# A change to a kernel

A Trainium2 kernel in raw Bass. Each change is traced through the code before it is run; then its result is given, and at the end why.

## The inputs

From the reference program:

~~~python
kernel_name = 'mk_perceiver_d1_seqx_r2_8ba40d'
~~~

The reference program's inputs, by name, type and shape:

~~~text
x: float32 [1, 256, 512]
ctx_1024: float32 [1, 25088, 512]
L0_xattn_w_q: float32 [512, 512]
L0_xattn_w_k: float32 [512, 512]
L0_xattn_w_v: float32 [512, 512]
L0_xattn_w_o: float32 [512, 512]
L0_attn_Wq_down: float32 [512, 1024]
L0_attn_Wk_down: float32 [512, 1024]
L0_attn_Wv_down: float32 [512, 1024]
L0_attn_Wq_up_c: float32 [64, 16]
L0_attn_Wq_up_e: float32 [64, 16]
L0_attn_Wk_up_c: float32 [64, 16]
L0_attn_Wk_up_e: float32 [64, 16]
L0_attn_Wv_up: float32 [64, 32]
L0_attn_Wc: float32 [512, 512]
L0_ffn_clip_x: float32 [1]
L0_ffn_clip_down: float32 [1]
L0_ffn_w_gate: float32 [1408, 512]
L0_ffn_w_up: float32 [1408, 512]
L0_ffn_w_down: float32 [512, 1408]
~~~

## The kernel

This version passes the check below. Parts that the changes do not touch are left out, as marked.

~~~python
from contextlib import ExitStack
import concourse.bass as bass
from concourse import mybir
F32 = mybir.dt.float32
F32R = mybir.dt.float32r
BF16 = mybir.dt.bfloat16
ALU = mybir.AluOpType
ACT = mybir.ActivationFunctionType
AX = mybir.AxisListType
P = 128
D = 512
T = 256
H = 16
DH = D // H
C = D // P
QT = T // P
BK = 512
KT = BK // P
HG = H // C
HP = 2 * HG
STEPS = HP * QT
ROWS = 3 * DH
L = 64
I = 1408
IT = I // P
HIDDEN_PARTS = ((0, 3), (3, 7), (7, IT))
QMAX = 127.0
ROUND = 1.5 * 2 ** 23
EPS = 1e-5
WEIGHT_STEPS = 7
FAR = 3.0e38
def need(engine, semaphore, value):
    if not isinstance(value, int) or value > 0:
        engine.wait_ge(semaphore, value)
def perceiver_layer(nc, x, ctx, wq, wk, wv, wo, wq_down, wk_down, wv_down, wq_up_c, wq_up_e, wk_up_c, wk_up_e,
                    wv_up, wc, clip_x, clip_down, w_gate_up, w_down, identity, cos, sin, mask, turned_dram,
                    rows_dram, inverse_dram, integers_dram, scales_dram, out):
    NB = ctx.shape[0]
    HALVES = 2 * NB
    ROUNDS = (2, (HALVES - 3) // 4)
    LAST = HALVES + 2
    with ExitStack() as stack:
        def sem(name):
            return stack.enter_context(nc.semaphore(name))
        def psum(name):
            return stack.enter_context(nc.psum_tensor(name, [P, 2, 512], F32))
        place = [(nc.sbuf_base + 31) // 32 * 32]
        def sb(name, shape, dtype, at=None):
            size = 1
            for n in shape[1:]:
                size *= n
            size = (size * (2 if dtype == BF16 else 4) + 31) // 32 * 32
            if at is None:
                at = place[0]
                place[0] += size
            return nc.alloc_sbuf_tensor_at(name, shape, dtype, offset=at)
        ident = sb("ident", [P, P], F32)
        small = sb("small", [P, 128], F32)
# ... lines 59 to 100 left out
        spot = [wk_at]
        def over(name, shape, dtype=F32, at=None):
            size = 4 if dtype == F32 else 2
            for n in shape[1:]:
                size *= n
            if at is None:
                at = spot[0]
                spot[0] += size
            return sb(name, shape, dtype, at=at)
        wo_sb = over("wo_sb", [P, C, D])
        down_at = spot[0]
        v_down_at = probs_at + 6 * C * I
        down_sb = [over("down_sb0", [P, C, H * L]), over("down_sb1", [P, C, H * L]),
                   over("down_sb2", [P, C, H * L], at=v_down_at)]
        gate_t = over("gate_t", [P, C, I], BF16)
        wc_sb = over("wc_sb", [P, C, D])
        up_sb = [over(f"up_sb{i}", [P, 2 * DH]) for i in range(3)]
        turn_sb = [over(f"turn_sb{i}", [P, 2 * DH]) for i in range(2)]
        cos_sb = over("cos_sb", [P, T])
        sin_sb = over("sin_sb", [P, T])
        mask_sb = over("mask_sb", [P, QT, T])
        ident_bf = over("ident_bf", [P, P], BF16)
        assert spot[0] <= k_hi_at
        spot[0] = k_hi_at
        x1 = over("x1", [P, QT, D])
        rot_plain = over("rot_plain", [P, C, T])
        rot_turned = over("rot_turned", [P, C, T], at=spot[0])
        normed1 = over("normed1", [P, QT, D])
        normed1_t = over("normed1_t", [P, C, T])
        silu = over("silu", [P, IT, T], at=spot[0])
        hidden = over("hidden", [P, IT, T], at=spot[0] + 4 * IT * T)
        latent = [over(f"latent{i}", [P, H // 2, T]) for i in range(3)]
        assert 8 * IT * T <= 12 * (H // 2) * T and spot[0] <= probs_at
        q_masked = over("q_masked", [P, HG, C, T], at=down_at)
        spot[0] = down_at + 16384
        y_t = over("y_t", [P, C, T])
        masked = [over(f"masked{i}", [P, QT, T]) for i in range(2)]
        att = [over(f"att{i}", [P, QT, T]) for i in range(2)]
        att_t = [over(f"att_t{i}", [P, QT, T]) for i in range(2)]
        k_t = over("k_t", [P, C, T], at=o_acc_at)
        v_nat = over("v_nat", [P, QT, D], at=o_acc_at + 4096)
        spot[0] = probs_at
        down_raw = over("down_raw", [P, C, I])
        down_q = over("down_q", [P, C, I], BF16)
        spot[0] = v_down_at + 4 * C * H * L
        assert spot[0] >= k_stack_at + 4 * H * BK
# ... lines 147 to 157 left out
        ps_proj = psum("ps_proj")
        ps_tile = psum("ps_tile")
        ps_unit = psum("ps_unit")
        ps_out = psum("ps_out")
# ... lines 162 to 226 left out
        blocks_turned = sem("blocks_turned")
        attended_projected = sem("attended_projected")
        x1_made = sem("x1_made")
        normed1_made = sem("normed1_made")
        normed1_turned = sem("normed1_turned")
        normed1_t_made = sem("normed1_t_made")
        latent_projected = sem("latent_projected")
        latent_made = sem("latent_made")
        q_masked_zeroed = sem("q_masked_zeroed")
        up_projected = sem("up_projected")
        rotated = sem("rotated")
        v_up_projected = sem("v_up_projected")
        v_nat_made = sem("v_nat_made")
        head_scored = sem("head_scored")
        head_masked = sem("head_masked")
        head_maxed = sem("head_maxed")
        head_exped = sem("head_exped")
        head_inverted = sem("head_inverted")
        head_normed = sem("head_normed")
        head_turned = sem("head_turned")
        head_t_made = sem("head_t_made")
        att_t_zeroed = sem("att_t_zeroed")
        head_used = sem("head_used")
        y_made = sem("y_made")
# ... lines 251 to 277 left out
        def halves(engine, body):
            for h in range(4 * ROUNDS[0]):
                body(h, h % 4, h // 4)
            with engine.Fori(*ROUNDS) as m:
                for r in range(4):
                    body(4 * m + r, r, m)
            for h in range(4 * ROUNDS[1], LAST + 1):
                body(h, h % 4, h // 4)
# ... lines 286 to 288 left out
        def turn_groups():
            groups = []
            for turn in turns:
                last = groups[-1] if groups else []
                if last and len(last) < 8 and last[0][1] is turn[1] and last[0][3] == turn[3]:
                    last.append(turn)
                else:
                    groups.append([turn])
            return groups
        TURNS = len(turn_groups())
        GATE_TURNS = sum(group[0][0] is gate_q for group in turn_groups())
        EARLY_TURNS = 3 * GATE_TURNS // 2
        def gate_turn(h, s):
            n = STEPS * (h - HALVES - 1) + s - STEPS // 2 if isinstance(h, int) else -1
            return n // 3 if n >= 0 and n % 3 == 0 and n // 3 < GATE_TURNS else None
        def turn_source(n):
            return turn_banks[n % 2][:, 0:P * len(turn_groups()[n])]
        def turn_target(n):
            _, dst, t, c = turn_groups()[n][0]
            return dst[:, c, P * t:P * (t + len(turn_groups()[n]))]
        def latent_banks(i):
            return (ps_unit, ps_out) if i == 1 else (ps_proj, ps_tile)
        def head_bank(h):
            return (ps_proj, ps_tile)[h % 4 // 2][:, h % 2, :]
        def head_stats(h, what, t):
            at = 32 + 8 * (h % 2) + 2 * what + t
            return small[:, at:at + 1]
        def hidden_bank(it):
            return (ps_proj, ps_tile)[it % 4 // 2]
        def weight_round(m):
            return not isinstance(m, int) or 1 <= m <= 2 * IT
        def in_range(h, first, last):
            return not isinstance(h, int) or first <= h <= last
        def stacked_count(r, m, back):
            return 3 * HG // 2 * 16 * (m + (r - back) // 4 + 1)
        @block.sync
        def _(sync):
            sync.dma_start(tokens[:], x).then_inc(tokens_landed, 16)
            sync.dma_start(ident[:], identity).then_inc(tokens_landed, 16)
            sync.dma_start(wk_raw[:], wk).then_inc(wk_landed, 16)
            sync.dma_start(ctx_raw[:], ctx[0]).then_inc(ctx_landed, 16)
# ... lines 330 to 333 left out
            for r, part in enumerate((q_hi, q_lo, q_hi)):
                for j in range(HG):
                    sync.dma_start(q_stack[DH * r:DH * (r + 1), j::HG, :].bitcast(F32),
                                   part[DH * j:DH * (j + 1), :, :].bitcast(F32)).then_inc(q_stacked, 16)
            def spread_row(rows, chunk, landed):
                sync.dma_start(
                    alpha_cols[:, chunk, :],
                    bass.AP(tensor=rows.tensor, offset=chunk * HG * T, ap=[[T, HG], [0, DH], [1, T]])
                ).then_inc(landed, 16)
            def half(h, r, m):
# ... lines 344 to 375 left out
                if in_range(h, 0, HALVES - 1):
                    need(sync, unit_scored, STEPS * (h - 3))
                    sync.wait_ge(k_hi_made, 2 * h + 2)
                    for row, part in ((0, k_hi), (1, k_hi), (2, k_lo)):
                        if row == 2:
                            sync.wait_ge(k_lo_made, 2 * h + 2)
                        for j in range(HG):
                            sync.dma_start(
                                k_stack[r // 2][DH * row:DH * (row + 1), HP * eta + j:HP * (eta + 1):HG, :]
                                .bitcast(F32), part[DH * j:DH * (j + 1), :, :].bitcast(F32)).then_inc(k_stacked[j // 2][r], 16)
                if in_range(h, 2, HALVES + 1):
                    done = h - 2
# ... lines 388 to 425 left out
            sync.dma_start(scales_dram.rearrange("c p -> p c"), small[:, 86:86 + C],
                           allow_slow_non_contiguous=True).then_inc(down_scales_stored, 16)
            sync.wait_ge(down_scales_stored, 16)
            sync.dma_start(down_scale_row[:], scales_dram.rearrange("c p -> (c p)").partition_broadcast(P)
# ... lines 430 to 436 left out
        def _(pool):
            nc.gpsimd.memset(o_acc[:], 0.0).then_inc(zeroed, 1)
            pool.wait_ge(zeroed, 1)
            nc.gpsimd.memset(k_stack[0][ROWS:ROWS + 2, :, :].bitcast(F32), 1.0).then_inc(ones_made, 1)
            def split_low(blk, parity, c):
                pool.wait_ge(ctx_hi_made, C * blk + c + 1)
                need(pool, v_projected, KT * (blk - 1))
                nc.gpsimd.tensor_tensor(ctx_lo[parity][:, c, :], ctx_raw[:, c, :],
                                        ctx_hi[parity][:, c, :].bitcast(F32), ALU.subtract
                                        ).then_inc(ctx_lo_made, 1)
            pool.wait_ge(ones_made, 1)
            for c in range(C):
                split_low(0, 0, c)
            pool.wait_ge(w_lo_made, 2)
            pool.wait_ge(q_projected, 1)
            pool.wait_ge(ctx_lo_made, C)
            nc.gpsimd.memset(k_stack[1][ROWS:ROWS + 2, :, :].bitcast(F32), 1.0).then_inc(ones_made, 1)
            pool.wait_ge(ones_made, 2)
            def half(h, r, m):
                for a in range(2):
                    if in_range(h, 3, LAST):
                        group = 2 * (h - 3) + a
                        chunk = 2 * ((r + 1) % 2) + a
                        pool.wait_ge(alpha_landed[(r + 1) % 2], 32 * (2 * m + (r - 3) // 2 + 1))
                        need(pool, out_added, group - 3)
                        if isinstance(h, int) and h == 3 and a == 0:
                            pool.wait_ge(zeroed, 1)
                        nc.gpsimd.tensor_tensor(o_acc[:, chunk, :], o_acc[:, chunk, :],
                                                alpha_cols[:, chunk, :], ALU.mult).then_inc(out_scaled, 1)
                if r % 2 == 1 and in_range(h, 1, HALVES - 3):
                    for c in range(C):
                        split_low(2 * m + r // 2 + 1, (r // 2 + 1) % 2, c)
            halves(pool, half)
            for i in range(2):
                pool.wait_ge(row_amax_made, i + 1)
                nc.gpsimd.partition_all_reduce(small[:, 22 + i:23 + i], small[:, 20 + i:21 + i], P,
                                               bass.bass_isa.ReduceOp.max).then_inc(amax_made, 1)
        @block.scalar
        def _(act):
            act.wait_ge(root_asked, 1)
            nc.scalar.activation(small[:, 4:6], small[:, 2:4], ACT.Sqrt).then_inc(root_taken, 1)
            def half(h, r, m):
                if r == 3 and weight_round(m):
                    act.wait_ge(weight_steps, WEIGHT_STEPS * m)
                    nc.scalar.dma_start(integers_dram[m - 1], weight_int[:]).then_inc(weight_stored, 16)
                for s in range(STEPS):
                    if in_range(h, 3, LAST):
                        unit = STEPS * (h - 3) + s
                        pair = (STEPS // 2) * (h - 3) + s // 2
                        act.wait_ge(unit_scored, unit + 1)
                        need(act, pair_used, pair - 3)
                        nc.scalar.activation(probs[:, (s // 2) % KT, s % 2, :], ps_unit[:, s % 2, :],
                                             ACT.Exp).then_inc(unit_exped, 1)
                    if in_range(h, 1, HALVES):
                        tile = STEPS * (h - 1) + s
                        eta = (r - 1) % 2
                        act.wait_ge(tile_maxed, tile + 1)
                        if s == 0:
                            need(act, sums_updated, h - 2)
# ... lines 496 to 498 left out
                    if s == 1 and in_range(h, 2, HALVES + 1):
                        act.wait_ge(diffs_made, h - 1)
                        need(act, stats_turned, h - 2)
                        need(act, sums_scaled, 2 * (h - 2))
                        nc.scalar.activation(stats[:, 4:6, :], diffs[:], ACT.Exp).then_inc(diffs_exped, 1)
            halves(act, half)
            def move_turns(first, last):
                for n in range(first, last):
                    act.wait_ge(ffn_turned, n + 1)
                    nc.scalar.copy(turn_target(GATE_TURNS + n), turn_source(GATE_TURNS + n)
                                   ).then_inc(ffn_t_made, 1)
            move_turns(0, 1)
            act.wait_ge(root_asked, 2)
            nc.scalar.activation(small[:, 4:6], small[:, 2:4], ACT.Sqrt).then_inc(root_taken, 1)
            move_turns(1, EARLY_TURNS - GATE_TURNS)
            for i in range(3):
                for j, bank in enumerate(latent_banks(i)):
                    act.wait_ge(latent_projected, 2 * i + j + 1)
                    nc.scalar.copy(latent[i][:, 4 * j:4 * j + 4, :].rearrange("p c t -> p (c t)"),
                                   bank[:].rearrange("p b n -> p (b n)")).then_inc(latent_made, 1)
            act.wait_ge(clip_asked, 1)
            nc.scalar.activation(small[:, 18:20], small[:, 16:18], ACT.Exp, scale=-1.0).then_inc(clip_exped, 1)
            act.wait_ge(v_up_projected, 1)
            nc.scalar.copy(v_nat[:], ps_out[:]).then_inc(v_nat_made, 1)
            for h in range(H + 1):
                if h < H:
                    for t in range(QT):
                        act.wait_ge(head_maxed, h + 1)
                        need(act, head_turned, h - 1)
                        nc.scalar.activation(att[h % 2][:, t, :], masked[h % 2][:, t, :], ACT.Exp,
                                             bias=head_stats(h, 0, t), accum_out=head_stats(h, 1, t)
                                             ).then_inc(head_exped, 1)
                if h > 0:
                    act.wait_ge(head_turned, h)
                    need(act, head_used, h - 2)
                    b = (h - 1) % 2
                    nc.scalar.copy(att_t[b][:, 0, :], ps_unit[:, b, 0:T]).then_inc(head_t_made, 1)
                    nc.scalar.copy(att_t[b][:, 1, P:T], ps_unit[:, b, T:T + P]).then_inc(head_t_made, 1)
            move_turns(EARLY_TURNS - GATE_TURNS, EARLY_TURNS - GATE_TURNS + 3)
            act.wait_ge(root_asked, 3)
            nc.scalar.activation(small[:, 4:6], small[:, 2:4], ACT.Sqrt).then_inc(root_taken, 1)
            move_turns(EARLY_TURNS - GATE_TURNS + 3, TURNS - GATE_TURNS)
            act.wait_ge(scales_made, 1)
            for it in range(IT):
                act.wait_ge(ffn_up_projected, it + 1)
                nc.scalar.activation(silu[:, it, :], hidden_bank(it)[:, it % 2, 0:T], ACT.Silu,
                                     scale=small[:, 64 + it:65 + it]).then_inc(silu_made, 1)
        @block.vector
        def _(dve):
            steps = [0]
            def own(instruction):
                steps[0] += 1
                instruction.then_inc(chain, 1)
                dve.wait_ge(chain, steps[0])
            def split_high(blk, parity, c):
                dve.wait_ge(ctx_landed, 16 * (blk + 1))
                need(dve, v_projected, KT * (blk - 1))
                nc.vector.tensor_copy(ctx_hi[parity][:, c, :], ctx_raw[:, c, :]).then_inc(ctx_hi_made, 1)
            def own_all(instructions):
                for instruction in instructions:
                    steps[0] += 1
                    instruction.then_inc(chain, 1)
                dve.wait_ge(chain, steps[0])
            def layer_norm(source, result, count, add=None):
                variance, root, new = small[:, 2:4], small[:, 4:6], small[:, 6:8]
                parts, moments = small[:, 110:122], small[:, 122:126]
# ... lines 565 to 570 left out
                own_all([nc.vector.bn_aggr(moments[:, 2 * t:2 * (t + 1)], parts[:, 6 * t:6 * (t + 1)])
                         for t in range(QT)])
                nc.vector.tensor_scalar(variance, moments[:, 1:4:2], EPS, None, ALU.add).then_inc(root_asked, 1)
                dve.wait_ge(root_taken, count)
                own(nc.vector.reciprocal(new, root))
# ... lines 576 to 588 left out
            for raw, landed, hi, lo, i in ((wk_raw, wk_landed, wk_hi, wk_lo, 0),
# ... lines 590 to 595 left out
                if i == 0:
# ... lines 597 to 599 left out
                    nc.vector.tensor_copy(normed_t[:].rearrange("p c t -> p (c t)"),
                                          ps_unit[:].rearrange("p b n -> p (b n)")).then_inc(normed_t_made, 1)
            dve.wait_ge(q_projected, 1)
            nc.vector.tensor_scalar(q_nat[:].rearrange("p c t -> p (c t)"),
# ... lines 604 to 610 left out
            def move_y(chunk):
                dve.wait_ge(head_used, HG * (chunk + 1))
                nc.vector.tensor_copy(y_t[:, chunk, :], ps_out[:, chunk % 2, 0:T]).then_inc(y_made, 1)
            def to_integers(result, scratch, values, inverse):
                own(nc.vector.tensor_scalar(scratch, values, inverse, QMAX, ALU.mult, ALU.min))
                own(nc.vector.tensor_scalar(scratch, scratch, -QMAX - 1.0, ROUND, ALU.max, ALU.add))
                own(nc.vector.tensor_scalar(result, scratch, ROUND, None, ALU.subtract))
            def quantise_rows(raw, result, tiles, at, done):
                scale = small[:, at:at + tiles]
                own(nc.vector.tensor_reduce(scale, raw[:], AX.X, ALU.max, apply_absolute_value=True))
                own(nc.vector.tensor_scalar(scale, scale, 1.0 / QMAX, None, ALU.mult))
                own(nc.vector.reciprocal(small[:, 100:100 + tiles], scale))
                for t in range(tiles):
                    own(nc.vector.tensor_scalar(raw[:, t, :], raw[:, t, :], small[:, 100 + t:101 + t], QMAX,
                                                ALU.mult, ALU.min))
                own(nc.vector.tensor_scalar(raw[:], raw[:], -QMAX - 1.0, ROUND, ALU.max, ALU.add))
                own(nc.vector.tensor_scalar(result[:], raw[:], ROUND, None, ALU.subtract))
                nc.vector.engine_nop().then_inc(done, 1)
            def scale_of(i):
                dve.wait_ge(amax_made, i + 1)
                scale = small[:, 24 + i:25 + i]
                own(nc.vector.tensor_tensor(scale, small[:, 18 + i:19 + i], small[:, 22 + i:23 + i], ALU.mult))
                own(nc.vector.tensor_scalar(scale, scale, 1.0 / QMAX, None, ALU.mult))
                own(nc.vector.reciprocal(small[:, 26 + i:27 + i], scale))
            def k_high(h, r, m, a):
                dve.wait_ge(k_projected, 2 * h + a + 1)
                for late in range(2):
                    need(dve, k_stacked[late][(r - 1) % 4], stacked_count(r, m, 1))
                nc.vector.tensor_copy(k_hi[:, a, :], ps_proj[:, a, :]).then_inc(k_hi_made, 1)
            def k_low(h, a):
                dve.wait_ge(k_hi_made, 2 * h + a + 1)
                nc.vector.tensor_tensor(k_lo[:, a, :], ps_proj[:, a, :], k_hi[:, a, :].bitcast(F32),
                                        ALU.subtract).then_inc(k_lo_made, 1)
            def v_copy(h, r, m, a):
                dve.wait_ge(v_projected, 2 * h + a + 1)
                need(dve, pair_used, STEPS * (2 * m + r // 2 - 1))
                nc.vector.tensor_copy(v_sb[r // 2 % 2][:, 2 * (r % 2) + a, :], ps_proj[:, a, :]
                                      ).then_inc(v_made, 1)
            def add_out(group, chunk):
                dve.wait_ge(pair_used, KT * (group + 1))
                dve.wait_ge(out_scaled, group + 1)
                nc.vector.tensor_tensor(o_acc[:, chunk, :], o_acc[:, chunk, :],
                                        ps_out[:, chunk % 2, 0:T], ALU.add).then_inc(out_added, 1)
            def half(h, r, m):
                eta = r % 2
                done = h - 2
                now, before = (r // 2 + 1) % 2, r // 2
                for s in range(STEPS):
                    if in_range(h, 1, HALVES):
                        tile = STEPS * (h - 1) + s
                        dve.wait_ge(tile_scored, tile + 1)
                        nc.vector.tensor_reduce(block_neg_max[:, (r - 1) % 2, s:s + 1], ps_tile[:, s % 2, :],
                                                AX.X, ALU.max, negate=True).then_inc(tile_maxed, 1)
                    if s in (4, 8) and in_range(h, 0, HALVES - 1):
                        k_high(h, r, m, s // 4 - 1)
# ... lines 666 to 695 left out
                    if s == 6 and in_range(h, 2, HALVES + 1):
                        dve.wait_ge(tile_summed, STEPS * (h - 1))
                        need(dve, sums_updated, done)
                        nc.vector.tensor_tensor(sum_parts[:, 0, :], row_sum[:, eta, :], stats[:, 4, :],
                                                ALU.mult).then_inc(sums_scaled, 1)
                        nc.vector.tensor_tensor(sum_parts[:, 1, :], block_sum[:, eta, :], stats[:, 5, :],
                                                ALU.mult).then_inc(sums_scaled, 1)
                        dve.wait_ge(sums_scaled, 2 * (done + 1))
                        nc.vector.tensor_tensor(row_sum[:, eta, :], sum_parts[:, 0, :], sum_parts[:, 1, :],
                                                ALU.add).then_inc(sums_updated, 1)
                    if s == 8 and isinstance(h, int) and h == HALVES + 1:
                        dve.wait_ge(sums_updated, HALVES)
# ... lines 708 to 711 left out
                    if s == 2 and isinstance(h, int) and h == HALVES + 1:
                        dve.wait_ge(v_projected, 2 * HALVES)
                        own_all([nc.vector.memset(w[:], 0.0) for w in up_sb + turn_sb])
                        nc.vector.engine_nop().then_inc(blocks_zeroed, 1)
                        nc.vector.tensor_copy(ident_bf[:], ident[:]).then_inc(ident_bf_made, 1)
                    n = gate_turn(h, s - 1)
                    if n is not None:
# ... lines 719 to 751 left out
            dve.wait_ge(out_added, 2 * HALVES)
            nc.vector.tensor_tensor(o_acc[:], o_acc[:], alpha_cols[:], ALU.mult).then_inc(out_divided, 1)
            def residual(projected):
                def add(t):
                    dve.wait_ge(projected, t + 1)
                    own(nc.vector.tensor_tensor(x1[:, t, :], x1[:, t, :], ps_proj[:, t, :], ALU.add))
                return add
            dve.wait_ge(x_again, 16)
            layer_norm(x1, normed1, 2, residual(attended_projected))
            nc.vector.engine_nop().then_inc(normed1_made, 1)
            dve.wait_ge(normed1_turned, 1)
            nc.vector.tensor_copy(normed1_t[:].rearrange("p c t -> p (c t)"),
                                  ps_unit[:].rearrange("p b n -> p (b n)")).then_inc(normed1_t_made, 1)
            dve.wait_ge(attn_landed, 16 * 16)
            for w, turned in zip(up_sb, turn_sb):
                for k in range(2):
                    rows, e = slice(L * k, L * (k + 1)), DH * k + DH // 2
                    own(nc.vector.tensor_scalar(turned[rows, e:e + DH // 2:2], w[rows, e + 1:e + DH // 2:2], -1.0,
                                                None, ALU.mult))
                    own(nc.vector.tensor_copy(turned[rows, e + 1:e + DH // 2:2], w[rows, e:e + DH // 2:2]))
            nc.vector.engine_nop().then_inc(blocks_turned, 1)
            dve.wait_ge(ffn_landed, 16 * 3)
            quantise_rows(down_raw, down_q, C, 86, down_quantised)
            nc.vector.engine_nop().then_inc(clip_asked, 1)
            dve.wait_ge(clip_exped, 1)
            own(nc.vector.tensor_scalar(small[:, 18:20], small[:, 18:20], 1.0, None, ALU.add))
            own(nc.vector.reciprocal(small[:, 18:20], small[:, 18:20]))
            dve.wait_ge(latent_projected, 2)
            own(nc.vector.memset(q_masked[:], 0.0))
            dve.wait_ge(latent_projected, 4)
            for b in range(2):
                own(nc.vector.memset(att_t[b][:, 1, 0:P], 0.0))
            for i, scale in ((0, DH ** -0.5), (1, 1.0)):
                plain, turned = (ps_unit, ps_out) if i == 0 else (ps_proj, ps_tile)
                dve.wait_ge(up_projected, i + 1)
                for c in range(C):
                    nc.vector.scalar_tensor_tensor(rot_plain[:, c, :], plain[:, c // 2, T * (c % 2):T * (c % 2 + 1)],
                                                   scale, cos_sb[:], ALU.mult, ALU.mult)
                for c in range(C):
                    last = nc.vector.scalar_tensor_tensor(rot_turned[:, c, :],
                                                          turned[:, c // 2, T * (c % 2):T * (c % 2 + 1)],
                                                          scale, sin_sb[:], ALU.mult, ALU.mult)
                own(last)
                if i == 0:
                    for j in range(HG):
                        rows = slice(DH * j, DH * (j + 1))
                        last = nc.vector.tensor_tensor(q_masked[rows, j, :, :], rot_plain[rows, :, :],
                                                       rot_turned[rows, :, :], ALU.add)
                    last.then_inc(rotated, 1)
                    dve.wait_ge(rotated, 1)
                else:
                    nc.vector.tensor_tensor(k_t[:], rot_plain[:], rot_turned[:], ALU.add).then_inc(rotated, 1)
            for h in range(H + 1):
                if h < H:
                    b = h % 2
                    dve.wait_ge(head_scored, h + 1)
                    need(dve, head_exped, 2 * (h - 1))
                    nc.vector.tensor_tensor(masked[b][:].rearrange("p t k -> p (t k)"), head_bank(h),
                                            mask_sb[:].rearrange("p t k -> p (t k)"), ALU.add
                                            ).then_inc(head_masked, 1)
                    dve.wait_ge(head_masked, h + 1)
                    nc.vector.tensor_reduce(small[:, 32 + 8 * b:34 + 8 * b], masked[b][:], AX.X, ALU.max,
                                            negate=True).then_inc(head_maxed, 1)
                if h > 0:
                    b = (h - 1) % 2
                    dve.wait_ge(head_exped, 2 * h)
                    nc.vector.reciprocal(small[:, 36 + 8 * b:38 + 8 * b], small[:, 34 + 8 * b:36 + 8 * b]
                                         ).then_inc(head_inverted, 1)
                    dve.wait_ge(head_inverted, h)
                    for t in range(QT):
                        nc.vector.tensor_scalar(att[b][:, t, 0:P * (t + 1)], att[b][:, t, 0:P * (t + 1)],
                                                head_stats(h - 1, 2, t), None, ALU.mult).then_inc(head_normed, 1)
                if h % HG == 2 and h > HG:
                    move_y(h // HG - 1)
            move_y(C - 1)
            layer_norm(x1, normed1, 3, residual(y_projected))
            nc.vector.engine_nop().then_inc(normed2_made, 1)
            nc.vector.tensor_reduce(small[:, 20:21], normed1[:], AX.XY, ALU.max, apply_absolute_value=True
                                    ).then_inc(row_amax_made, 1)
            scale_of(0)
            nc.vector.tensor_scalar(small[:, 64:64 + 2 * IT], weight_scales[:], small[:, 24:25], None, ALU.mult
                                    ).then_inc(scales_made, 1)
            dve.wait_ge(scales_made, 1)
# ... lines 835 to 847 left out
            dve.wait_ge(hidden_maxed, IT)
            nc.vector.tensor_reduce(small[:, 21:22], small[:, 94:94 + IT], AX.X, ALU.max).then_inc(row_amax_made, 1)
            scale_of(1)
            for first, last in HIDDEN_PARTS:
# ... lines 852 to 855 left out
            for t in range(QT):
                dve.wait_ge(ffn_down_projected, t + 1)
                own(nc.vector.scalar_tensor_tensor(y2[:, t, :], ps_out[:, t, :], small[:, 25:26], down_scale_row[:],
                                                   ALU.mult, ALU.mult))
                nc.vector.tensor_tensor(x1[:, t, :], x1[:, t, :], y2[:, t, :], ALU.add).then_inc(result_made, 1)
        @block.tensor
        def _(pe):
# ... lines 863 to 879 left out
            SPLIT = (0, 4, 8, 11, 12)
# ... lines 881 to 917 left out
            def turn_group(n, done):
                for k, (src, _, t, c) in enumerate(turn_groups()[n]):
                    last = nc.tensor.transpose(turn_banks[n % 2][:, P * k:P * (k + 1)],
                                               src[:, t, P * c:P * (c + 1)], ident_bf[:])
                last.then_inc(done, 1)
# ... lines 923 to 990 left out
            def turn_weights(first, last):
                for n in range(first - GATE_TURNS, last - GATE_TURNS):
                    need(pe, ffn_t_made, n - 1)
                    turn_group(n + GATE_TURNS, ffn_turned)
# ... lines 995 to 1004 left out
            def turn_rows(rows, done):
                for c in range(C):
                    for t in range(QT):
                        last = nc.tensor.transpose(
                            ps_unit[:, c // 2, T * (c % 2) + P * t:T * (c % 2) + P * (t + 1)],
                            rows[:, t, P * c:P * (c + 1)], ident[:])
                last.then_inc(done, 1)
# ... lines 1012 to 1016 left out
            for i in range(3):
                for b, banks in enumerate(latent_banks(i)):
# ... lines 1019 to 1021 left out
                    for lc in range(4):
                        for c in range(C):
                            at = P * (4 * b + lc)
                            last = nc.tensor.matmul(banks[:, lc // 2, T * (lc % 2):T * (lc % 2 + 1)],
                                                    down_sb[i][:, c, at:at + P], normed1_t[:, c, :],
                                                    start=(c == 0), stop=(c == C - 1))
                    last.then_inc(latent_projected, 1)
            pe.wait_ge(blocks_turned, 1)
            for i in range(2):
                pe.wait_ge(latent_made, (4, 6)[i])
                for w, banks in ((up_sb[i], latent_banks(1 - i)[0]), (turn_sb[i], latent_banks(1 - i)[1])):
                    for hp in range(H // 2):
                        c, k = hp // 2, hp % 2
                        last = nc.tensor.matmul(banks[2 * DH * k:2 * DH * (k + 1), c // 2, T * (c % 2):T * (c % 2 + 1)],
                                                w[:], latent[i][:, hp, :], start=True, stop=True)
                last.then_inc(up_projected, 1)
            pe.wait_ge(rotated, 1)
            for t in range(QT):
                for hp in range(H // 2):
                    last = nc.tensor.matmul(ps_out[:, t, 2 * DH * hp:2 * DH * (hp + 1)],
                                            latent[2][:, hp, P * t:P * (t + 1)], up_sb[2][:],
                                            start=True, stop=True)
            last.then_inc(v_up_projected, 1)
            def head_scores(h):
                c, j = h // HG, h % HG
                need(pe, head_masked, h - 3)
                for t in range(QT):
                    last = nc.tensor.matmul(head_bank(h)[:, T * t:T * (t + 1)],
                                            q_masked[:, j, c, P * t:P * (t + 1)], k_t[:, c, :],
                                            start=True, stop=True)
                last.then_inc(head_scored, 1)
            def head_turns(h):
                pe.wait_ge(head_normed, 2 * (h + 1))
                need(pe, head_t_made, 2 * (h - 1))
                for n, (kt, t) in enumerate(((0, 0), (0, 1), (1, 1))):
                    last = nc.tensor.transpose(ps_unit[:, h % 2, P * n:P * (n + 1)],
                                               att[h % 2][:, t, P * kt:P * (kt + 1)], ident[:])
                last.then_inc(head_turned, 1)
            def head_output(h):
                c, j = h // HG, h % HG
                pe.wait_ge(head_t_made, 2 * (h + 1))
                if j == 0:
                    need(pe, y_made, c - 1)
                for kt in range(QT):
                    last = nc.tensor.matmul(ps_out[DH * j:DH * (j + 1), c % 2, 0:T],
                                            v_nat[:, kt, DH * h:DH * (h + 1)], att_t[h % 2][:, kt, :],
                                            start=(kt == 0), stop=(kt == QT - 1))
                last.then_inc(head_used, 1)
            pe.wait_ge(rotated, 2)
            pe.wait_ge(v_nat_made, 1)
            for h in range(H + 3):
                if h < H:
                    head_scores(h)
                if 2 <= h < H + 2:
                    head_turns(h - 2)
                if h >= 3:
                    head_output(h - 3)
            pe.wait_ge(y_made, C)
            for t in range(QT):
                for c in range(C):
                    last = nc.tensor.matmul(ps_proj[:, t, :], y_t[:, c, P * t:P * (t + 1)], wc_sb[:, c, :],
                                            start=(c == 0), stop=(c == C - 1))
                last.then_inc(y_projected, 1)
            pe.wait_ge(down_quantised, 1)
            pe.wait_ge(head_masked, H)
            turn_weights(EARLY_TURNS, TURNS - 3)
            pe.wait_ge(normed2_made, 1)
            turn_rows(normed1, x_turned)
            turn_weights(TURNS - 3, TURNS)
            pe.wait_ge(x_q_made, 1)
            pe.wait_ge(ffn_t_made, TURNS - GATE_TURNS)
            for it in range(IT):
                need(pe, hidden_made, it - 3)
                for k, w in enumerate((gate_t, up_t)):
                    for c in range(C):
                        last = nc.tensor.matmul(hidden_bank(it)[:, it % 2, T * k:T * (k + 1)],
                                                w[:, c, P * it:P * (it + 1)], x_q[:, c, :],
                                                start=(c == 0), stop=(c == C - 1))
# ... lines 1100 to 1108 left out
def rope_tables():
    import numpy as np
    inv = (1.0 / np.float32(10000.0) ** (np.arange(0, DH // 2, 2, dtype=np.float32) / np.float32(DH // 2))).astype(np.float32)
    angle = (np.arange(T, dtype=np.float32)[:, None] * inv[None, :]).astype(np.float32)
    angle = np.concatenate((angle, angle), axis=1).T
    cos = np.concatenate((np.ones((DH // 2, T), np.float32), np.cos(angle)))
    sin = np.concatenate((np.zeros((DH // 2, T), np.float32), np.sin(angle)))
    return np.tile(cos, (HG, 1)).astype(np.float32), np.tile(sin, (HG, 1)).astype(np.float32)
def kernel(**inputs):
    import numpy as np
    import concourse.bacc as bacc
    from concourse.bass_utils import run_bass_kernel_spmd
    def a(name):
        return np.asarray(inputs[name])
    def chunked(w):
        return np.ascontiguousarray(w.reshape(-1, P, w.shape[1]).transpose(1, 0, 2))
    token = np.arange(T)
    causal = np.where(token[None, :] <= token[:, None], 0.0, -FAR).astype(np.float32)
    cos, sin = rope_tables()
    arrays = {
        "x": chunked(a("x")[0]),
        "ctx": np.ascontiguousarray(a("ctx_1024")[0].reshape(-1, BK, C, P).transpose(0, 3, 2, 1)),
        "wq": chunked(a("L0_xattn_w_q").T), "wk": chunked(a("L0_xattn_w_k").T),
        "wv": chunked(a("L0_xattn_w_v").T), "wo": chunked(a("L0_xattn_w_o").T),
        "wq_down": chunked(a("L0_attn_Wq_down")), "wk_down": chunked(a("L0_attn_Wk_down")),
        "wv_down": chunked(a("L0_attn_Wv_down")),
        "wq_up_c": a("L0_attn_Wq_up_c"), "wq_up_e": a("L0_attn_Wq_up_e"),
        "wk_up_c": a("L0_attn_Wk_up_c"), "wk_up_e": a("L0_attn_Wk_up_e"),
        "wv_up": a("L0_attn_Wv_up"), "wc": chunked(a("L0_attn_Wc")),
        "clip_x": a("L0_ffn_clip_x"), "clip_down": a("L0_ffn_clip_down"),
        "w_gate_up": np.concatenate((a("L0_ffn_w_gate"), a("L0_ffn_w_up"))).reshape(2 * IT, P, D),
        "w_down": chunked(a("L0_ffn_w_down")),
        "identity": np.eye(P, dtype=np.float32), "cos": cos, "sin": sin, "mask": chunked(causal),
    }
    nc = bacc.Bacc("TRN2", target_bir_lowering=False, num_devices=1)
    aps = {n: nc.dram_tensor(f"in_{n}", v.shape, F32, kind="ExternalInput").ap() for n, v in arrays.items()}
    turned = nc.dram_tensor("turned_stats", (P, 6 * STEPS), F32, kind="Internal").ap()
    rows = nc.dram_tensor("rows", (H, T), F32, kind="Internal").ap()
    inverse = nc.dram_tensor("inverse_sums", (H, T), F32, kind="Internal").ap()
    integers = nc.dram_tensor("integer_weights", (2 * IT, P, D), BF16, kind="Internal").ap()
    scales = nc.dram_tensor("down_scales", (C, P), F32, kind="Internal").ap()
    out = nc.dram_tensor("out_0", (P, QT, D), F32, kind="ExternalOutput").ap()
# ... lines 1151 to 1154 left out
    got = result.results[0]["out_0"].reshape(P, QT, D)
    return np.ascontiguousarray(got.transpose(1, 0, 2)).reshape(1, T, D)
~~~

## The check

Each version is built for the chip and then run in the instruction-level simulator with its race detector on. The run must end, and the outputs must be finite and agree with the reference within bounds. A version can fail by a data race, a semaphore race, a deadlock, NaN or inf, wrong values, a read of memory that it has not written, or a refusal by the build. The simulator fills memory that was never written with NaN and refuses most reads of bytes that still belong to an earlier tile.

## Change 1, to the kernel above

~~~diff
--- before.py
+++ after.py
@@ -118,7 +118,8 @@
         turn_sb = [over(f"turn_sb{i}", [P, 2 * DH]) for i in range(2)]
         cos_sb = over("cos_sb", [P, T])
         sin_sb = over("sin_sb", [P, T])
-        mask_sb = over("mask_sb", [P, QT, T])
+        mask_sb = over("mask_sb", [P, P])
+        mask_bf = over("mask_bf", [P, P], BF16)
         ident_bf = over("ident_bf", [P, P], BF16)
         assert spot[0] <= k_hi_at
         spot[0] = k_hi_at
@@ -134,7 +135,6 @@
         q_masked = over("q_masked", [P, HG, C, T], at=down_at)
         spot[0] = down_at + 16384
         y_t = over("y_t", [P, C, T])
-        masked = [over(f"masked{i}", [P, QT, T]) for i in range(2)]
         att = [over(f"att{i}", [P, QT, T]) for i in range(2)]
         att_t = [over(f"att_t{i}", [P, QT, T]) for i in range(2)]
         k_t = over("k_t", [P, C, T], at=o_acc_at)
@@ -233,12 +233,13 @@
         latent_projected = sem("latent_projected")
         latent_made = sem("latent_made")
         q_masked_zeroed = sem("q_masked_zeroed")
+        q_plain_read = sem("q_plain_read")
+        mask_made = sem("mask_made")
         up_projected = sem("up_projected")
         rotated = sem("rotated")
         v_up_projected = sem("v_up_projected")
         v_nat_made = sem("v_nat_made")
         head_scored = sem("head_scored")
-        head_masked = sem("head_masked")
         head_maxed = sem("head_maxed")
         head_exped = sem("head_exped")
         head_inverted = sem("head_inverted")
@@ -310,6 +311,8 @@
             return (ps_unit, ps_out) if i == 1 else (ps_proj, ps_tile)
         def head_bank(h):
             return (ps_proj, ps_tile)[h % 4 // 2][:, h % 2, :]
+        def head_tile(h, t):
+            return head_bank(h)[:, P * t:P * (2 * t + 1)]
         def head_stats(h, what, t):
             at = 32 + 8 * (h % 2) + 2 * what + t
             return small[:, at:at + 1]
@@ -467,6 +470,9 @@
                     for c in range(C):
                         split_low(2 * m + r // 2 + 1, (r // 2 + 1) % 2, c)
             halves(pool, half)
+            pool.wait_ge(latent_projected, 2)
+            nc.gpsimd.memset(q_masked[:], 0.0).then_inc(q_masked_zeroed, 1)
+            pool.wait_ge(q_masked_zeroed, 1)
             for i in range(2):
                 pool.wait_ge(row_amax_made, i + 1)
                 nc.gpsimd.partition_all_reduce(small[:, 22 + i:23 + i], small[:, 20 + i:21 + i], P,
@@ -519,13 +525,13 @@
             act.wait_ge(clip_asked, 1)
             nc.scalar.activation(small[:, 18:20], small[:, 16:18], ACT.Exp, scale=-1.0).then_inc(clip_exped, 1)
             act.wait_ge(v_up_projected, 1)
-            nc.scalar.copy(v_nat[:], ps_out[:]).then_inc(v_nat_made, 1)
+            nc.scalar.copy(v_nat[:], ps_unit[:]).then_inc(v_nat_made, 1)
             for h in range(H + 1):
                 if h < H:
                     for t in range(QT):
-                        act.wait_ge(head_maxed, h + 1)
+                        act.wait_ge(head_maxed, 2 * h + t + 1)
                         need(act, head_turned, h - 1)
-                        nc.scalar.activation(att[h % 2][:, t, :], masked[h % 2][:, t, :], ACT.Exp,
+                        nc.scalar.activation(att[h % 2][:, t, 0:P * (t + 1)], head_tile(h, t), ACT.Exp,
                                              bias=head_stats(h, 0, t), accum_out=head_stats(h, 1, t)
                                              ).then_inc(head_exped, 1)
                 if h > 0:
@@ -770,14 +776,13 @@
                                                 None, ALU.mult))
                     own(nc.vector.tensor_copy(turned[rows, e + 1:e + DH // 2:2], w[rows, e:e + DH // 2:2]))
             nc.vector.engine_nop().then_inc(blocks_turned, 1)
+            nc.vector.tensor_copy(mask_bf[:], mask_sb[:]).then_inc(mask_made, 1)
             dve.wait_ge(ffn_landed, 16 * 3)
             quantise_rows(down_raw, down_q, C, 86, down_quantised)
             nc.vector.engine_nop().then_inc(clip_asked, 1)
             dve.wait_ge(clip_exped, 1)
             own(nc.vector.tensor_scalar(small[:, 18:20], small[:, 18:20], 1.0, None, ALU.add))
             own(nc.vector.reciprocal(small[:, 18:20], small[:, 18:20]))
-            dve.wait_ge(latent_projected, 2)
-            own(nc.vector.memset(q_masked[:], 0.0))
             dve.wait_ge(latent_projected, 4)
             for b in range(2):
                 own(nc.vector.memset(att_t[b][:, 1, 0:P], 0.0))
@@ -785,14 +790,18 @@
                 plain, turned = (ps_unit, ps_out) if i == 0 else (ps_proj, ps_tile)
                 dve.wait_ge(up_projected, i + 1)
                 for c in range(C):
-                    nc.vector.scalar_tensor_tensor(rot_plain[:, c, :], plain[:, c // 2, T * (c % 2):T * (c % 2 + 1)],
-                                                   scale, cos_sb[:], ALU.mult, ALU.mult)
+                    last = nc.vector.scalar_tensor_tensor(rot_plain[:, c, :],
+                                                          plain[:, c // 2, T * (c % 2):T * (c % 2 + 1)],
+                                                          scale, cos_sb[:], ALU.mult, ALU.mult)
+                if i == 0:
+                    last.then_inc(q_plain_read, 1)
                 for c in range(C):
                     last = nc.vector.scalar_tensor_tensor(rot_turned[:, c, :],
                                                           turned[:, c // 2, T * (c % 2):T * (c % 2 + 1)],
                                                           scale, sin_sb[:], ALU.mult, ALU.mult)
                 own(last)
                 if i == 0:
+                    dve.wait_ge(q_masked_zeroed, 1)
                     for j in range(HG):
                         rows = slice(DH * j, DH * (j + 1))
                         last = nc.vector.tensor_tensor(q_masked[rows, j, :, :], rot_plain[rows, :, :],
@@ -806,12 +815,9 @@
                     b = h % 2
                     dve.wait_ge(head_scored, h + 1)
                     need(dve, head_exped, 2 * (h - 1))
-                    nc.vector.tensor_tensor(masked[b][:].rearrange("p t k -> p (t k)"), head_bank(h),
-                                            mask_sb[:].rearrange("p t k -> p (t k)"), ALU.add
-                                            ).then_inc(head_masked, 1)
-                    dve.wait_ge(head_masked, h + 1)
-                    nc.vector.tensor_reduce(small[:, 32 + 8 * b:34 + 8 * b], masked[b][:], AX.X, ALU.max,
-                                            negate=True).then_inc(head_maxed, 1)
+                    for t in range(QT):
+                        nc.vector.tensor_reduce(head_stats(h, 0, t), head_tile(h, t), AX.X, ALU.max,
+                                                negate=True).then_inc(head_maxed, 1)
                 if h > 0:
                     b = (h - 1) % 2
                     dve.wait_ge(head_exped, 2 * h)
@@ -1035,20 +1041,21 @@
                         last = nc.tensor.matmul(banks[2 * DH * k:2 * DH * (k + 1), c // 2, T * (c % 2):T * (c % 2 + 1)],
                                                 w[:], latent[i][:, hp, :], start=True, stop=True)
                 last.then_inc(up_projected, 1)
-            pe.wait_ge(rotated, 1)
+            pe.wait_ge(q_plain_read, 1)
             for t in range(QT):
                 for hp in range(H // 2):
-                    last = nc.tensor.matmul(ps_out[:, t, 2 * DH * hp:2 * DH * (hp + 1)],
+                    last = nc.tensor.matmul(ps_unit[:, t, 2 * DH * hp:2 * DH * (hp + 1)],
                                             latent[2][:, hp, P * t:P * (t + 1)], up_sb[2][:],
                                             start=True, stop=True)
             last.then_inc(v_up_projected, 1)
             def head_scores(h):
                 c, j = h // HG, h % HG
-                need(pe, head_masked, h - 3)
+                need(pe, head_exped, 2 * (h - 3))
                 for t in range(QT):
-                    last = nc.tensor.matmul(head_bank(h)[:, T * t:T * (t + 1)],
-                                            q_masked[:, j, c, P * t:P * (t + 1)], k_t[:, c, :],
-                                            start=True, stop=True)
+                    nc.tensor.matmul(head_tile(h, t), q_masked[:, j, c, P * t:P * (t + 1)],
+                                     k_t[:, c, 0:P * (t + 1)], start=True, stop=False)
+                    last = nc.tensor.matmul(head_bank(h)[:, 2 * P * t:2 * P * t + P], ident_bf[:], mask_bf[:],
+                                            start=False, stop=True)
                 last.then_inc(head_scored, 1)
             def head_turns(h):
                 pe.wait_ge(head_normed, 2 * (h + 1))
@@ -1068,10 +1075,12 @@
                                             start=(kt == 0), stop=(kt == QT - 1))
                 last.then_inc(head_used, 1)
             pe.wait_ge(rotated, 2)
-            pe.wait_ge(v_nat_made, 1)
+            pe.wait_ge(mask_made, 1)
             for h in range(H + 3):
                 if h < H:
                     head_scores(h)
+                if h == 2:
+                    pe.wait_ge(v_nat_made, 1)
                 if 2 <= h < H + 2:
                     head_turns(h - 2)
                 if h >= 3:
@@ -1083,7 +1092,7 @@
                                             start=(c == 0), stop=(c == C - 1))
                 last.then_inc(y_projected, 1)
             pe.wait_ge(down_quantised, 1)
-            pe.wait_ge(head_masked, H)
+            pe.wait_ge(head_exped, 2 * H)
             turn_weights(EARLY_TURNS, TURNS - 3)
             pe.wait_ge(normed2_made, 1)
             turn_rows(normed1, x_turned)
@@ -1123,7 +1132,7 @@
     def chunked(w):
         return np.ascontiguousarray(w.reshape(-1, P, w.shape[1]).transpose(1, 0, 2))
     token = np.arange(T)
-    causal = np.where(token[None, :] <= token[:, None], 0.0, -FAR).astype(np.float32)
+    causal = np.where(token[None, :P] <= token[:P, None], 0.0, -FAR).astype(np.float32)
     cos, sin = rope_tables()
     arrays = {
         "x": chunked(a("x")[0]),
@@ -1138,7 +1147,7 @@
         "clip_x": a("L0_ffn_clip_x"), "clip_down": a("L0_ffn_clip_down"),
         "w_gate_up": np.concatenate((a("L0_ffn_w_gate"), a("L0_ffn_w_up"))).reshape(2 * IT, P, D),
         "w_down": chunked(a("L0_ffn_w_down")),
-        "identity": np.eye(P, dtype=np.float32), "cos": cos, "sin": sin, "mask": chunked(causal),
+        "identity": np.eye(P, dtype=np.float32), "cos": cos, "sin": sin, "mask": causal,
     }
     nc = bacc.Bacc("TRN2", target_bir_lowering=False, num_devices=1)
     aps = {n: nc.dram_tensor(f"in_{n}", v.shape, F32, kind="ExternalInput").ap() for n, v in arrays.items()}
~~~

### Trace

1. Hunks. Constants: DH=32, C=4, QT=2, HG=4, T=256.
- `mask_sb` shrinks to [128,128] fp32; new `mask_bf` [128,128] bf16.
- `masked` is removed; `att`, `att_t` move down 4096 bytes.
- Semaphores `q_plain_read`, `mask_made` added, `head_masked` removed.
- New `head_tile(h, t)`: columns of `head_bank(h)`.
- Pool: memset of `q_masked`, increments `q_masked_zeroed`.
- ACT: `v_nat` copied from `ps_unit`; Exp reads `head_tile` in PSUM, waits `head_maxed >= 2h+t+1`.
- DVE: cast to `mask_bf`; memset of `q_masked` removed; `q_plain_read` increment; wait on `q_masked_zeroed`; `tensor_reduce` per t from PSUM.
- PE: v-up matmuls go to `ps_unit` after `q_plain_read`; scores get a mask matmul; the `v_nat_made` wait moves to h == 2; the final wait becomes `head_exped >= 32`.
- Host: mask is [128,128].

2. Placement. The first region goes from 2048 bytes to 512 + 256, so the assert is looser. `att` now starts at down_at+20480 and `att_t` at down_at+24576. Each `down_sb` is 4·1024·4 = 16384 bytes, so `att_t` still lies over `down_sb1`, and its memset still follows `latent_projected >= 4`. `att` is first written after `head_maxed`, long after. The DMA that loads `mask_sb` is left out.

3. Is `mask_bf` written before use? The DVE cast comes after `dve.wait_ge(attn_landed, 16 * 16)`. PE waits `mask_made >= 1` before the head loop. The neighbours on DVE, the `engine_nop` and `quantise_rows`, touch other bytes. -3.0e38 lies inside the bf16 range (about 3.39e38), so it stays finite. Identity times mask gives 0 or -3e38, with no overflow.

4. Pool memset of `q_masked` (at `down_at`, over `down_sb0`). `latent_projected >= 2` means both i = 0 groups have finished reading `down_sb[0]`. DVE waits `q_masked_zeroed` before its `tensor_tensor` writes. SBUF is legal for Pool. Pool's later `row_amax_made` wait comes after the memset, so there is no cycle.

5. v-up into `ps_unit`. The last readers before it are the ACT copy of latent 1 and DVE's `rot_plain` for i = 0.
- The ACT copy is covered by `latent_made >= 4`.
- The DVE reads are covered by `q_plain_read`, attached to the last of four in-order reads.
- DVE then reads `ps_out` (turned), `ps_proj` and `ps_tile`, which are other banks.
- ACT copies `ps_unit` after `v_up_projected`. The next writer, `head_turns(0)`, runs at h = 2 behind `v_nat_made >= 1`.
- `head_output(0)` at h = 3 reads `v_nat` after that wait. It writes `ps_out` after `rotated >= 2`, which follows the DVE read of `ps_out`.

6. Scores and accumulation. `head_tile(h,0)` is columns 0:128 and `head_tile(h,1)` is columns 128:384 of one 2 KiB bank.
- t = 0: start matmul on 0:128, then the mask accumulates on 0:128.
- t = 1: the start matmul clears the bank's bits and writes 128:384 from `k_t[:, c, 0:256]`. The mask accumulates on `2*P*t` = 256:384, which holds keys 128 to 255, the diagonal block.
- The Trainium skill, "PSUM — Partial Sum Buffer", states that a first matmul clears bits and not data. The t = 0 group is already complete, so its values survive.
- Every masked row keeps its diagonal entry, so the maximum is finite. Masked entries give exp(about -3e38) = 0.
- `att[:, 0, 128:256]` is no longer written. The normalisation reads `0:P*(t+1)`, and the transposes use (kt,t) = (0,0), (0,1), (1,1), so nothing reads it.

7. Bank reuse by PE. Heads h and h-4 share a bank. `head_exped >= 2(h-3)` for h = 4 is 2, meaning both Exp of head 0 are done. The t = 1 Exp followed `head_maxed >= 2`, so both reduces are done as well. For h = 15 the value is 24, covering heads 0 to 11, and 11 is the previous user. The final `head_exped >= 32` equals the 32 increments. DVE's `need(head_exped, 2(h-1))` still protects the stats slot.

8. ACT and DVE in one bank. Do the two engines now touch the same bank unordered? Before the change only DVE read `head_bank(h)`; ACT read `masked` in SBUF. Now, for h = 0:
- DVE waits `head_scored >= 1`, then issues the reduce for t = 0 (columns 0:128, `head_maxed` → 1) and at once the reduce for t = 1 (columns 128:384, `head_maxed` → 2). No wait stands between them.
- ACT for t = 0 waits `head_maxed >= 2*0+0+1 = 1`. `need(act, head_turned, -1)` emits nothing. ACT then reads `ps_proj[:, 0, 0:128]`.
- The DVE reduce for t = 1 reads `ps_proj[:, 0, 128:384]`, the same bank on all 128 partitions. It waits on no `head_exped`, and ACT's t = 0 Exp does not wait for `head_maxed >= 2`.
- Nothing orders the two, and both are released by the completion of the first reduce.

The Trainium skill, "PSUM — Partial Sum Buffer", states that any two different engines on one bank and quadrant collide. This includes a ScalarE read against a VectorE read, and it includes disjoint columns. It advises guarding by bank, not by address. The same pattern recurs at h = 7 (wait 15, reduce 16 unordered, bank `ps_tile[:, 1]`) and at h = 15 (wait 31 against reduce 32). The t = 1 Exp waits for 2h+2 and is clean.

The passing code's cross-attention orders its reduce before the ACT step on `tile_maxed`, one reduce per bank. The ACT instruction there is left out.

9. Remaining waits, for a deadlock cycle.
- ACT h waits `head_turned >= h-1`, and PE reaches `head_turns(h-2)` at loop h, after `head_scores(h)`.
- `head_scores(4)` needs `head_exped >= 2`, which depends only on head 0.
- `head_scores(h)` needs the Exp of head h-4, which needs turn h-6, issued at loop h-4.
- `head_turns(h-2)` needs `head_normed` of head h-2, issued at DVE loop h-1, which needs score h-1, already issued.
- ACT's `clip_asked` and `v_up_projected` waits precede the loop, and the last wait before `q_plain_read` is `up_projected >= 1`.
No cycle forms.

10. Build legality. A bf16 matmul accumulating onto an fp32 matmul writes fp32 PSUM, and both of its operands are bf16. Whether the builder objects to the mixed group, the Trainium skill does not say. The reduce takes one PSUM input, and the Exp reads PSUM with an SBUF bias.

11. Weighing. Values, counts and buffer reuse close in steps 2 to 7 and 9. The open fault is step 8: the ACT Exp for t = 0 and the DVE reduce for t = 1 read one PSUM bank with no semaphore between them, from head 0 onward. The missing order follows from the printed lines on every schedule. A pass remains possible only if the detector ignores two reads of disjoint columns. A refusal of the mixed-dtype group is less likely. The forecast is a data race reported as a PSUM bank conflict.

Verdict before the run: it fails with a data race (chance of passing: 24 in 100).

### Result

The version failed with a data race.

~~~text
PsumBankConflict: PSUM bank conflict (core 0): Activation READ(ps_proj) and the earlier DVE READ(ps_proj) both use PSUM bank 0, partitions 0-31, and nothing orders them: the earlier instruction is DVE instruction #3690 and engine Activation is only synchronized with DVE instructions through #3689.
Prior Instruction I-5109 : DVE TensorReduce out=[dt.float32@small_50_set+33:[[128, 128], [1, 1]]] in=[dt.float32@ps_proj_set+128:[[1024, 128], [1, 256]]] op=AluOpType.max axis=AxisListType.X negate=True  update:S[head_maxed]++1
Current Instruction I-2950 : ACT Activation wait:S[head_maxed]>=1 out=[dt.float32@att0_118_set:[[512, 128], [1, 128]], dt.float32@small_50_set+34:[[128, 128], [1, 1]]] in=[dt.float32@ps_proj_set:[[1024, 128], [1, 128]], dt.float32@small_50_set+32:[[128, 128], [1, 1]], 1, 0] func=ActivationFunctionType.Exp  update:S[head_exped]++1
~~~

## Trying a fix

Step 8 found this fault. I-2950 is the `t = 0` Exp of head 0, released by `head_maxed` >= 1; I-5109, DVE #3690, is the `t = 1` reduce of the same `ps_proj` bank, while the wait covers only #3689. The Exp must wait for both reduces of its head.

~~~diff
--- before.py
+++ after.py
@@ -530,5 +530,5 @@
                 if h < H:
                     for t in range(QT):
-                        act.wait_ge(head_maxed, 2 * h + t + 1)
+                        act.wait_ge(head_maxed, QT * (h + 1))
                         need(act, head_turned, h - 1)
                         nc.scalar.activation(att[h % 2][:, t, 0:P * (t + 1)], head_tile(h, t), ACT.Exp,
~~~

`QT * (h + 1)` counts both reduces of head h, so neither Exp can meet a DVE read in its bank; the next head's reduces use another bank. Both increments depend only on scores and on Exps two heads back, so no cycle forms, and the last wait, 32, equals the total. The remaining risk is a fault further on, in the mask accumulation values or the left-out users of the changed banks. Chance of passing: 88 in 100.

The patched version passed the check.

The run confirms that the simulator reports nothing once both reduces of a head precede its Exps; the patched version was not run on a chip. The patch cures the fault and gives up only the overlap that collided. The forecast's "depend only on scores and on Exps two heads back" is too narrow: DVE's `move_y` also waits on `head_used` in between, from h = 6. That wait closes no cycle.

## Why change 1 failed

The deciding rule comes from the Trainium skill, "PSUM — Partial Sum Buffer": two different engines on one bank and quadrant collide, reads against reads and disjoint columns included. The passing kernel was protected because ACT read `masked` in SBUF and only DVE read `head_bank(h)`. A chip would be harmed if the two reads overlap: that page reports error status 1004 and wrong data for colliding readers (not run on a chip).

The trace in hindsight. Step 8 decided it, and its counts for h = 7 (15) and h = 15 (31) hold. Its sentence that the completion of the first reduce releases both reads is right only for the Exp: no wait holds the `t = 1` reduce, which follows the first in DVE's queue after `head_scored`. Step 9 holds on recount too: the Exp of head h-4 waits `head_turned >= h-5`, which means the turns of heads 0 to h-6.

The patched version keeps the bf16 mask matmul on the fp32 group and passes, so the build accepts it, which settles step 10. Step 2 noted the left-out `mask_sb` load, and step 3 assumed that `attn_landed` covers it. The trace named no second fault, and the run showed none.

To carry over. When a change makes a second engine access a PSUM bank directly, check that each pair of accesses by different engines to one bank and quadrant, reads and disjoint columns included, is ordered one way or the other. A wait for only the access that produced an engine's own operand may leave another access to the bank unordered.
